# A change to a kernel

A Trainium2 kernel in raw Bass. Each change is traced through the code before it is run; then its result is given, and at the end why.

## The inputs

The reference program's inputs, by name, type and shape:

~~~text
x: float32 [64, 32, 512]
ctx_512: float32 [64, 257, 256]
L0_xattn_Wq: float32 [512, 512]
L0_xattn_Wkv: float32 [1024, 256]
L0_xattn_Wo: float32 [512, 512]
L0_attn_wq: float32 [512, 512]
L0_attn_w_down: float32 [512, 256]
L0_attn_wk_up: float32 [256, 512]
L0_attn_wv_up: float32 [256, 512]
L0_attn_wo: float32 [512, 512]
L0_ffn_Wr: float32 [512, 8]
L0_ffn_W1: float32 [8, 512, 768]
L0_ffn_W2: float32 [8, 768, 512]
L0_ffn_W3: float32 [8, 512, 768]
~~~

## The kernel

This version passes the check below. Parts that the changes do not touch are left out, as marked.

~~~python
from contextlib import ExitStack
import numpy as np
import concourse.bass as bass
from concourse import mybir
from concourse.alu_op_type import AluOpType as ALU
F32 = mybir.dt.float32
F32R = mybir.dt.float32r
I32 = mybir.dt.int32
U32 = mybir.dt.uint32
ACT = mybir.ActivationFunctionType
AX_X = mybir.AxisListType.X
P = 128
# ... lines 13 to 56 left out
def cross_attention(nc, x_in, ctx_in, Wq, Wkv, Wo, x_res, ident, quad_mask, vlast_dram, ahead):
    n_tile = x_res.shape[1]
    C = x_res.shape[2]
    B, NK, L = ctx_in.shape
    KC = C // P
    KL = L // P
    NQ = C // P
    HD = 32
    BT = P // HD
    CH = 2
# ... lines 67 to 70 left out
    with ExitStack() as ctx:
        def sb(name, shape, dt=F32):
            return ctx.enter_context(nc.sbuf_tensor(name, shape, dt))
        def sem(name):
            return ctx.enter_context(nc.semaphore(name))
# ... lines 76 to 93 left out
        def statistics(dve, i):
# ... lines 95 to 99 left out
            dve.tensor_scalar(mv[:, 1:2], mv[:, 1:2], EPS, None, ALU.add).then_inc(v_ln, 1)
# ... lines 101 to 110 left out
        with ExitStack() as setup:
            def sbs(name, shape, dt=F32):
                return setup.enter_context(nc.sbuf_tensor(name, shape, dt))
# ... lines 114 to 121 left out
            lo_done = setup.enter_context(nc.semaphore("w_lo"))
# ... lines 123 to 135 left out
            with nc.Block() as block:
# ... lines 137 to 185 left out
                def _(act):
                    for n, (_load, blocks, (hi, _lo), width) in enumerate(jobs):
                        act.wait_ge(turned, n + 1)
                        act.copy(hi, psum[n % 6][:, 0:len(blocks) * width]).then_inc(hi_done, 1)
                    act.wait_ge(turned, len(jobs) + 1)
                    act.copy(Kl_hi[:].rearrange("p m b -> p (m b)"), psum[6][:, 0:NQ * B]).then_inc(hi_done, 1)
                    act.wait_ge(turned, len(jobs) + 2)
                    act.copy(vl_hi[:], psum[7][0:B, :]).then_inc(hi_done, 1)
                @block.vector
                def _(dve):
# ... lines 196 to 198 left out
                    for n, (_load, blocks, (hi, lo), width) in enumerate(jobs[:n_split]):
                        dve.wait_ge(hi_done, n + 1)
                        dve.tensor_tensor(lo, psum[n % 6][:, 0:len(blocks) * width], hi.bitcast(F32),
                                          ALU.subtract).then_inc(lo_done, 1)
                    dve.wait_ge(hi_done, len(jobs) + 1)
                    dve.tensor_tensor(Kl_lo[:].rearrange("p m b -> p (m b)"), psum[6][:, 0:NQ * B],
                                      Kl_hi[:].bitcast(F32).rearrange("p m b -> p (m b)"),
                                      ALU.subtract).then_inc(lo_done, 1)
                    dve.wait_ge(hi_done, len(jobs) + 2)
                    dve.tensor_tensor(vl_lo[:], psum[7][0:B, :], vl_hi[:].bitcast(F32), ALU.subtract).then_inc(lo_done, 1)
# ... lines 209 to 211 left out
        V = sb("V", [P, 2, CH, C])
        Pr = sb("Pr", [P, NQ, KW])
        p_last = sb("p_last", [P, LAST_ROWS // NQ, NQ])
        PT = sb("PT", [P, CH, NQ, P])
# ... lines 216 to 221 left out
        xnT = sb("xnT", [P, KC, P])
# ... lines 223 to 239 left out
        with nc.Block() as block:
# ... lines 241 to 375 left out
            def own_heads(eng, i, j, hhs, done, pe_first):
                for hh in hhs:
                    r = slice(hh * HD, (hh + 1) * HD)
                    src = bank_o[r, :].rearrange("p (m q) -> p m q", m=NQ)[:, :, hh * HD:(hh + 1) * HD]
# ... lines 380 to 383 left out
            def _(act):
                def z_hi(s):
                    act.wait_ge(pe_T, s + 1)
                    act.copy(zT_hi[:].rearrange("p k c q -> p (k c q)"), bank_misc[:]).then_inc(a_T, 1)
                def x_out(i):
                    act.wait_ge(pe_X, i + 1)
                    act.copy(xnT[:].rearrange("p k q -> p (k q)"), bank_misc[:]).then_inc(a_X, 1)
# ... lines 391 to 401 left out
                def pt_out(s):
                    act.wait_ge(pe_PT, 2 * s + 2)
                    act.copy(PT[:, 1].rearrange("p m q -> p (m q)"), bank_pt[1][:]).then_inc(a_PT, 1)
                    act.wait_ge(pe_PL, s + 1)
                    need(act, g_PL, s)
                    act.copy(pl_parts[:], bank_o[0:LAST_ROWS, 0:P]).then_inc(a_PL, 1)
                def ot_hi(i):
                    act.wait_ge(a_O, BT * i + BT)
                    act.wait_ge(v_O, BT * i + BT)
                    act.copy(OT_hi[:], OT[:]).then_inc(a_OT, 1)
# ... lines 412 to 420 left out
                def body(i, first, last):
                    for j in range(BT):
# ... lines 423 to 432 left out
                        for c in range(CH):
                            act.wait_ge(pe_V, 2 * s + c + 1)
                            act.copy(V[:, j % 2, c, :], bank_kv[c][:]).then_inc(a_V, 1)
# ... lines 436 to 458 left out
            def _(dve):
                def z_lo(s):
                    dve.wait_ge(a_T, s + 1)
                    dve.tensor_tensor(zT_lo[:].rearrange("p k c q -> p (k c q)"), bank_misc[:],
                                      zT_hi[:].bitcast(F32).rearrange("p k c q -> p (k c q)"),
                                      ALU.subtract).then_inc(v_T, 1)
                def spread_lo(i):
                    dve.wait_ge(a_Qh, i + 1)
                    for hh in range(4):
                        r = slice(hh * HD, (hh + 1) * HD)
                        op = dve.tensor_tensor(Q_lo[r, :, :, r], Qp[r, :].rearrange("p (m b t) -> p m b t", m=NQ, b=BT),
                                               Q_hi[r, :, :, r].bitcast(F32), ALU.subtract)
                    op.then_inc(v_Q, 1)
                def pt_out(s, i, j):
                    dve.wait_ge(pe_PT, 2 * s + 1)
                    need(dve, pe_O, s)
                    dve.tensor_copy(PT[:, 0].rearrange("p m q -> p (m q)"), bank_pt[0][:]).then_inc(v_PT, 1)
# ... lines 476 to 479 left out
                    dve.tensor_tensor(pl_parts[low, :], bank_o[low, 0:P], pl_parts[low, :].bitcast(F32),
                                      ALU.subtract).then_inc(v_PL, 1)
                def ot_lo(i):
                    dve.wait_ge(a_OT, i + 1)
                    dve.tensor_tensor(OT_lo[:], OT[:], OT_hi[:].bitcast(F32), ALU.subtract).then_inc(v_OT, 1)
# ... lines 485 to 489 left out
                def add_residual(i):
                    dve.wait_ge(pe_OP, i + 1)
                    dve.tensor_tensor(x_res[:, i, :], bank_misc[:], x_res[:, i, :], ALU.add).then_inc(v_OP, 1)
# ... lines 493 to 495 left out
                def body(i, first, last):
                    for j in range(BT):
# ... lines 498 to 501 left out
                        for h in range(2):
                            dve.wait_ge(a_K, 2 * s + h + 1)
                            dve.tensor_tensor(K_lo[:, 2 * h:2 * h + 2, 0:LAST],
                                              bank_kv[h][:].rearrange("p (m q) -> p m q", m=2),
                                              K_hi[:, 2 * h:2 * h + 2, 0:LAST].bitcast(F32),
                                              ALU.subtract).then_inc(v_K, 1)
# ... lines 508 to 569 left out
    def done(self, op, name):
        assert self.names[self.next] == name, (name, self.names[self.next])
        self.next = (self.next + 1) % len(self.names)
        return op.then_inc(self.sem, 1)
    def wait(self, eng, i, name):
        need(eng, self.sem, len(self.names) * i + self.names.index(name) + 1)
def statistics(dve, steps, i, suffix, x, st6, mv, waiter):
    dve.memset(waiter[:], 0.0)
    steps.done(dve.bn_stats(st6[:], x), "stats" + suffix)
    steps.wait(dve, i, "stats" + suffix)
    dve.memset(waiter[:], 0.0)
    steps.done(dve.bn_aggr(mv[:], st6[:]), "aggr" + suffix)
    steps.wait(dve, i, "aggr" + suffix)
    steps.done(dve.tensor_scalar(mv[:, 1:2], mv[:, 1:2], EPS, None, ALU.add), "eps" + suffix)
def normalise(dve, steps, pool_steps, i, suffix, x, mv, rstd, out):
    pool_steps.wait(dve, i, "rstd" + suffix)
    steps.done(dve.tensor_scalar(out[:], x, mv[:, 0:1], rstd[:], ALU.subtract, ALU.mult), "xn" + suffix)
class SelfAttentionWeights:
    def __init__(self, nc, ctx, wq, w_down, wk_up, wv_up, wo, Wr, rope):
        def sb(name, shape):
            return ctx.enter_context(nc.sbuf_tensor(name, shape, F32))
        def rows(name, w):
            return sb(name, [P, w.shape[0] // P, w.shape[1]])
        self.q, self.down, self.k, self.v, self.o = (rows(*a) for a in (
            ("sa_wq", wq), ("sa_down", w_down), ("sa_wk", wk_up), ("sa_wv", wv_up), ("sa_wo", wo)))
        self.router = rows("sa_wr", Wr)
        self.rope = sb("rope_t", [P, 2, rope.shape[1] // 2])
        self.got = ctx.enter_context(nc.semaphore("sa_w_got"))
        self.loads = [(dst, src.rearrange("(k p) c -> p k c", p=P)) for dst, src in (
            (self.q, wq), (self.down, w_down), (self.k, wk_up), (self.v, wv_up), (self.o, wo), (self.router, Wr))]
        self.loads.append((self.rope, rope.rearrange("p (a d) -> p a d", a=2)))
    def load(self, sp):
        for dst, src in self.loads:
            sp.dma_start(dst[:], src).then_inc(self.got, 16)
    def wait(self, eng):
        eng.wait_ge(self.got, 16 * len(self.loads))
def self_attention_and_routing(nc, w, x_res, ident, xs_dram,
                               gate_w, row_all, pick_all, count, region, Tlen):
    n_tile, C = x_res.shape[1], x_res.shape[2]
    E = w.router.shape[2]
    L = w.down.shape[2]
    KC, KL, NQ, HD, BT = C // P, L // P, C // P, 32, P // Tlen
    NH = C // HD
    SCALE = HD ** -0.5
    assert HD == Tlen
    with ExitStack() as ctx:
        def sb(name, shape, dt=F32):
            return ctx.enter_context(nc.sbuf_tensor(name, shape, dt))
        def steps(name, names):
            return Steps(ctx.enter_context(nc.semaphore(name)), names)
        Wdown, Wg, rope_t = w.down, w.router, w.rope
        Wq_hi, Wq_lo = sb("sa_wq_hi", [P, KC, C], F32R), sb("sa_wq_lo", [P, KC, C], F32R)
# ... lines 622 to 628 stand in the diff
        start8 = sb("start8", [P, E])
        mhalf = sb("sa_mhalf", [P, 1])
        xn, xnT = sb("sa_xn", [P, C]), sb("sa_xnT", [P, KC, P])
        xT_hi, xT_lo = sb("sa_xT_hi", [P, KC, P], F32R), sb("sa_xT_lo", [P, KC, P], F32R)
        latT_hi, latT_lo = sb("latT_hi", [P, KL, P], F32R), sb("latT_lo", [P, KL, P], F32R)
        qraw, kraw = sb("qraw", [P, C]), sb("kraw", [P, C])
        part_cos, part_sin = sb("part_cos", [P, C]), sb("part_sin", [P, C])
        qr, kr = sb("qr", [P, C]), sb("kr", [P, C])
        Vt = sb("Vt", [P, C])
        Qd = sb("Qd", [P, NQ, BT, P])
        KT = sb("sa_KT", [P, NQ, P])
# ... lines 640 to 643 left out
        xn2, xn2T = sb("xn2", [P, C]), sb("xn2T", [P, KC, P])
# ... lines 645 to 647 left out
        lg, cand = sb("lg", [P, E]), sb("cand", [P, E])
        oh = sb("oh", [P, 2, E])
        best, top = sb("best", [P, 2]), sb("top", [P, 2])
        both, dest = sb("both", [P, E]), sb("dest", [P, E])
        prod, posf = sb("prod", [P, 2, E]), sb("posf", [P, 2])
        idx = sb("idx", [P, 2], U32)
        dl, ex = sb("dl", [P, 1]), sb("ex", [P, 2])
        bank = [ctx.enter_context(nc.psum_tensor(f"sa_bank{i}", [P, 512], F32)) for i in range(8)]
# ... lines 656 to 664 stand in the diff
        vC = steps("vC", "pt ov0 ov1 ov2 ov3 add")
        vD = steps("vD", "stats2 aggr2 eps2 xn2 lg top0 eq0 best0 oh0 less top1 eq1 best1 oh1 both dl e1 w0 w1 "
                         "dest prod pos idx cnt")
        gD = steps("gD", "rstd2")
        def has(i, k):
            return not isinstance(i, int) or i + k < n_tile
        def tiles(eng, body):
            for i in range(2):
                body(i)
            with eng.Fori(2, n_tile - 2) as i:
# ... lines 675 to 680 stand in the diff
            @block.tensor
# ... lines 682 to 700 stand in the diff
                    for m in range(KL):
                        for k in range(KC):
                            mm = pe.matmul(bank[2][:, m * P:(m + 1) * P], Wdown[:, k, m * P:(m + 1) * P],
                                           xnT[:, k, :], start=(k == 0), stop=(k == KC - 1))
                    pA.done(mm, "lat")
                def A_up(i, b, hi, lo, name):
                    for k in range(KL):
                        mm = product(pe, bank[b][:], (latT_hi[:, k, :], latT_lo[:, k, :]), (hi[:, k, :], lo[:, k, :]),
                                     k == 0, k == KL - 1)
                    pA.done(mm, name)
                def A_k(i):
                    aA.wait(pe, i, "latT")
                    vA.wait(pe, i, "latT")
# ... lines 714 to 731 stand in the diff
                        aA.wait(pe, i + 2, "kraw")
                    vD.wait(pe, i, "both")
# ... lines 734 to 763 stand in the diff
                    for m in range(NQ):
                        for b in range(BT):
                            at = (m * BT + b) * Tlen
                            mm = pe.matmul(bank[4][:, at:at + Tlen], Qd[:, m, b, :],
# ... lines 768 to 793 stand in the diff
                    if has(i, 1):
                        aA.wait(pe, i + 1, "qraw")
                    if isinstance(i, int) and i == 0:
                        pe.wait_ge(w_lo, 4)
                    for m in range(NQ):
                        mm = product(pe, bank[1][:], (OT_hi[:, m, :], OT_lo[:, m, :]), (Wo_hi[:, m, :], Wo_lo[:, m, :]),
                                     m == 0, m == NQ - 1)
                    pO.done(mm, "OP")
                tiles(pe, body)
                C_turn(n_tile - 1)
                C_gate(n_tile - 1)
                C_rank(n_tile - 1)
            def own(copy, dst, src, parts):
                for q in parts:
                    op = copy(dst(q), src(q))
                return op
            rows = [slice(q * HD, (q + 1) * HD) for q in range(4)]
            def split_q(copy, parts):
                return own(copy, lambda q: Qd[rows[q], :, :, rows[q]],
                           lambda q: bank[4][rows[q], :].rearrange("p (m b t) -> p m b t", m=NQ, b=BT), parts)
            def split_p(copy, parts):
                return own(copy, lambda q: PTd[rows[q], :, q, :],
                           lambda q: bank[5][rows[q], :].rearrange("p (m q) -> p m q", m=NQ), parts)
# ... lines 817 to 823 stand in the diff
                    return bank[b][:, 0:n].rearrange("p (k q) -> p k q", q=P)
                def weights_hi(n):
# ... lines 826 to 836 stand in the diff
                    aA.done(act.copy(qraw[:], bank[1][:]), "qraw")
                def A_lat(i):
                    pA.wait(act, i, "lat")
                    pA.wait(act, i - 1, "V")
                    aA.done(act.copy(latT_hi[:], out(2, L)), "latT")
                def A_kraw(i):
                    pA.wait(act, i, "K")
                    gA.wait(act, i - 1, "k2")
                    aA.done(act.copy(kraw[:], bank[2][:]), "kraw")
                def A_v(i):
                    pA.wait(act, i, "V")
                    pC.wait(act, i - 1, "PV3")
                    aV.done(act.copy(Vt[:], bank[3][:]), "V")
                def D_turn(i):
                    pD.wait(act, i, "XT2")
                    aD.done(act.copy(xn2T[:], out(0)), "xt2")
                def D_weight(i):
# ... lines 854 to 896 stand in the diff
                D_turn(n_tile - 1)
                D_weight(n_tile - 1)
            @block.vector
            def _(dve):
                def weights_lo(n):
                    raw, hi, lo = split_weights[n]
                    dve.wait_ge(w_hi, n + 1)
                    dve.tensor_tensor(flat(lo), flat(raw), flat(hi).bitcast(F32), ALU.subtract).then_inc(w_lo, 1)
# ... lines 905 to 916 stand in the diff
                    need(dve, sent, 32 * i)
# ... lines 918 to 924 stand in the diff
                        vD.wait(dve, i, f"top{n}")
                        vD.done(dve.scalar_tensor_tensor(cand[:], lg[:], top[:, n:n + 1], rank8[:],
                                                         ALU.is_equal, ALU.mult), f"eq{n}")
                        vD.wait(dve, i, f"eq{n}")
                        vD.done(dve.tensor_reduce(best[:, n:n + 1], cand[:], AX_X, ALU.max), f"best{n}")
                        vD.wait(dve, i, f"best{n}")
                        vD.done(dve.tensor_scalar(oh[:, n, :], rank8[:], best[:, n:n + 1], None, ALU.is_equal), f"oh{n}")
                        vD.wait(dve, i, f"oh{n}")
                        if n == 0:
                            vD.done(dve.scalar_tensor_tensor(lg[:], oh[:, 0, :], -3e38, lg[:], ALU.mult, ALU.add), "less")
                    vD.done(dve.tensor_tensor(both[:], oh[:, 0, :], oh[:, 1, :], ALU.add), "both")
                    vD.done(dve.tensor_tensor(dl[:], top[:, 1:2], top[:, 0:1], ALU.subtract), "dl")
                def D_place(i):
                    aD.wait(dve, i, "ew")
                    vD.done(dve.tensor_scalar(ex[:, 1:2], ex[:, 0:1], 1.0, None, ALU.add), "e1")
                    vD.wait(dve, i, "e1")
                    vD.done(dve.reciprocal(gate_w[:, i, 0:1], ex[:, 1:2]), "w0")
                    vD.wait(dve, i, "w0")
                    vD.done(dve.tensor_tensor(gate_w[:, i, 1:2], ex[:, 0:1], gate_w[:, i, 0:1], ALU.mult), "w1")
                    pD.wait(dve, i, "R")
                    vD.done(dve.tensor_tensor(dest[:], bank[2][:, 0:E], count[:], ALU.add), "dest")
                    vD.wait(dve, i, "dest")
                    vD.done(dve.tensor_tensor(prod[:], oh[:], dest[:].unsqueeze(1).to_broadcast([P, 2, E]), ALU.mult), "prod")
                    vD.wait(dve, i, "prod")
                    vD.done(dve.tensor_reduce(posf[:], prod[:], AX_X, ALU.add), "pos")
                    vD.wait(dve, i, "pos")
                    need(dve, sent, 32 * i)
                    dve.tensor_copy(row_all[:, i, :], posf[:])
                    dve.tensor_copy(pick_all[:, i, :], oh[:].rearrange("p n e -> p (n e)"))
                    vD.done(dve.tensor_copy(idx[:], posf[:]), "idx")
                    vD.done(dve.tensor_tensor(count[:], bank[2][:, E:2 * E], count[:], ALU.add), "cnt")
                    vD.wait(dve, i, "cnt")
# ... lines 957 to 974 stand in the diff
                        A_stats(i + 2)
                    pB.wait(dve, i, "S")
                    group = "p (g k) -> p g k"
                    vB.done(dve.tensor_reduce(mx[:], bank[4][:].rearrange(group, k=Tlen), AX_X, ALU.max), "mx")
                    vB.wait(dve, i, "mx")
# ... lines 980 to 985 stand in the diff
                        A_lat(i + 1)
                    vB.wait(dve, i, "sum")
                    vB.done(dve.reciprocal(ri[:], sm[:]), "rec")
# ... lines 989 to 1000 stand in the diff
                            op = dve.tensor_tensor(head_out(OT_lo, m, q), head_in(m, q), head_out(OT_hi, m, q).bitcast(F32),
                                                   ALU.subtract)
# ... lines 1003 to 1008 stand in the diff
                    D_stats(i)
                tiles(dve, body)
                D_norm(n_tile - 1)
                D_choose(n_tile - 1)
                D_place(n_tile - 1)
            @block.gpsimd
            def _(pool):
                pool.memset(mhalf[:], -0.5).then_inc(c_set, 1)
                pool.memset(ones[:], 1.0).then_inc(c_set, 1)
                pool.wait_ge(c_set, 2)
                def power(steps_in, steps_out, i, suffix, mv_, rstd_):
# ... lines 1020 to 1034 stand in the diff
                    pair = "p (h f e) -> p h f e"
                    for e in range(2):
                        op = pool.tensor_tensor(
                            part_sin[:].rearrange(pair, h=NH, e=2)[:, :, :, e],
                            src[:].rearrange(pair, h=NH, e=2)[:, :, :, 1 - e],
                            rope_t[:, 1, :].rearrange("p (f e) -> p f e", e=2)[:, :, e].unsqueeze(1)
                            .to_broadcast([P, NH, HD // 2]), ALU.mult)
# ... lines 1042 to 1048 stand in the diff
                    for n in range(2):
                        pool.indirect_dma_start(xs_dram, bass.IndirectOffsetOnAxis(ap=idx[:, n:n + 1], axis=0),
# ... lines 1051 to 1057 stand in the diff
                          allow_small_or_imprecise_dtypes=True).then_inc(c_set, 1)
                pool.iota(start8[:], pattern=[[region, E]], base=0, channel_multiplier=0,
                          allow_small_or_imprecise_dtypes=True).then_inc(c_set, 1)
                pool.wait_ge(c_set, 6)
                pool.tensor_copy(count[:], start8[:]).then_inc(c_set, 1)
# ... lines 1063 to 1080 stand in the diff
                tiles(pool, body)
                send(n_tile - 1)
                pool.wait_ge(sent, 32 * n_tile)
def tile_table(nc, xs_dram, count, row_all, pick_all, table, pos_all, E, n_work, rows, region, most):
    with ExitStack() as ctx:
        def sb(name, shape, dt=F32):
            return ctx.enter_context(nc.sbuf_tensor(name, shape, dt))
        n_step = most // rows
        n_pick = pick_all.shape[1] * 2
        zeros = sb("zeros", [P, rows // P, xs_dram.shape[1]])
# ... lines 1091 to 1097 left out
        ek, first, used, d1, d2, d3 = (sb(n, [P, n_work]) for n in ("t_ek", "t_first", "t_used", "t_d1", "t_d2", "t_d3"))
# ... lines 1099 to 1104 left out
        with nc.Block() as block:
            @block.gpsimd
            def _(pool):
                pool.iota(start[:], pattern=[[region, E]], base=0, channel_multiplier=0, **imprecise).then_inc(cs, 1)
                pool.iota(level[:], pattern=[[rows, n_step]], base=0, channel_multiplier=0, **imprecise).then_inc(cs, 1)
# ... lines 1110 to 1116 left out
            def _(dve):
# ... lines 1118 to 1126 left out
                chain(dve.tensor_tensor(n_row[:], count[:], start[:], ALU.subtract))
                chain(dve.tensor_tensor(cmp[:], n_row[:].unsqueeze(2).to_broadcast([P, E, n_step]),
                                        level[:].unsqueeze(1).to_broadcast([P, E, n_step]), ALU.is_gt))
                chain(dve.tensor_reduce(n_t[:], cmp[:], AX_X, ALU.add))
                chain(dve.tensor_tensor(trip[:], each_e(n_t, E), upto[:], ALU.mult))
                chain(dve.tensor_reduce(incl[:], trip[:], AX_X, ALU.add))
                chain(dve.tensor_tensor(past[:], each_e(incl, n_work),
                                        ks[:].unsqueeze(2).to_broadcast([P, n_work, E]), ALU.is_le))
                chain(dve.tensor_reduce(ek[:], past[:], AX_X, ALU.add))
                chain(dve.tensor_tensor(pastv[:], past[:], each_e(incl, n_work), ALU.mult))
                chain(dve.tensor_reduce(first[:], pastv[:], AX_X, ALU.max))
                chain(dve.tensor_scalar(used[:], ek[:], float(E), None, ALU.is_lt))
                chain(dve.tensor_tensor(d1[:], ks[:], first[:], ALU.subtract))
                chain(dve.tensor_tensor(d2[:], d1[:], used[:], ALU.mult))
                chain(dve.tensor_scalar(d1[:], d2[:], float(rows), None, ALU.mult))
                chain(dve.scalar_tensor_tensor(d3[:], ek[:], float(region), d1[:], ALU.mult, ALU.add))
# ... lines 1143 to 1145 left out
                chain(dve.tensor_tensor(shift[:], incl[:], n_t[:], ALU.subtract))
                chain(dve.tensor_scalar(shift[:], shift[:], float(rows), None, ALU.mult))
                chain(dve.tensor_tensor(shift[:], shift[:], start[:], ALU.subtract))
                chain(dve.tensor_tensor(moved[:], pick_all[:].rearrange("p i (n e) -> p (i n) e", e=E),
                                        each_e(shift, n_pick), ALU.mult))
                chain(dve.tensor_reduce(move[:], moved[:], AX_X, ALU.add))
                chain(dve.tensor_tensor(pos_all[:].rearrange("p i n -> p (i n)"),
                                        row_all[:].rearrange("p i n -> p (i n)"), move[:], ALU.add))
            @block.sync
            def _(sp):
                sp.wait_ge(cs, 6)
                sp.dma_start(xs_dram[E * region:E * region + rows, :]
                             .rearrange("(c p) w -> p c w", p=P), zeros[:]).then_inc(z, 16)
                sp.wait_ge(v, 1)
                for e in range(E):
                    at = sp.value_load(end_row[0:1, e:e + 1], min_val=e * region, max_val=e * region + most)
                    sp.dma_start(xs_dram[bass.ds(at, rows), :].rearrange("(c p) w -> p c w", p=P), zeros[:]).then_inc(z, 16)
                sp.wait_ge(z, 16 * (E + 1))
def experts(nc, W1, W3, W2, xs_dram, ys_dram, table, n_work, rows, ident):
    E, C, H = W1.shape
    KC, NH = C // P, H // P
    PAIR = 2
    NS = NH // PAIR
    CH = rows // P
    W = PAIR * P
    n_rows = xs_dram.shape[0]
    with ExitStack() as ctx:
        def sb(name, shape, dt=F32):
            return ctx.enter_context(nc.sbuf_tensor(name, shape, dt))
        def steps(name, names):
            return Steps(ctx.enter_context(nc.semaphore(name)), names)
        raw13, raw2 = sb("raw13", [P, NS, 2, KC, W]), sb("raw2", [P, NS, PAIR, C])
        hi13, lo13 = sb("hi13", [P, NS, 2, KC, W], F32R), sb("lo13", [P, NS, 2, KC, W], F32R)
        hi2, lo2 = sb("hi2", [P, NS, PAIR, C], F32R), sb("lo2", [P, NS, PAIR, C], F32R)
        xg = sb("xg", [P, CH, C])
        xT_hi, xT_lo = sb("xT_hi", [P, KC, rows], F32R), sb("xT_lo", [P, KC, rows], F32R)
        sl, af = sb("sl", [P, 2, rows]), sb("af", [P, 2, rows])
        a_hi, a_lo = sb("a_hi", [P, 2, rows], F32R), sb("a_lo", [P, 2, rows], F32R)
        ysb = sb("ysb", [P, CH, C])
        bank = [ctx.enter_context(nc.psum_tensor(f"mo_bank{i}", [P, 512], F32)) for i in range(6)]
        bank_hg, bank_y, bank_x = bank[0:2], bank[2:4], bank[4:6]
# ... lines 1187 to 1189 left out
        pM = steps("pM", "HG0 HG1 Y0 HG2 Y1 HG3 Y2 HG4 Y3 HG5 Y4 Y5")
        pX = steps("pX", "XT")
        pieces = [(c, q) for c in range(NS) for q in range(3)]
        aM, aX = steps("aM", "s0 s1 s2 s3 s4 s5 y"), steps("aX", "x0 x1")
        aW, vW = (steps(n, " ".join(f"p{c}{q}" for c, q in pieces)) for n in ("aW", "vW"))
        vM, vX = steps("vM", " ".join(f"m{j} h{j} a{j}" for j in range(NH)) + " y"), steps("vX", "x0 x1")
# ... lines 1196 to 1201 left out
        with nc.Block() as block:
            @block.sync
            def _(sp):
                def load(k):
                    e = sp.value_load(table[0:1, 0, bass.ds(k, 1)], min_val=0, max_val=E - 1)
                    row = sp.value_load(table[0:1, 1, bass.ds(k, 1)], min_val=0, max_val=n_rows - rows)
                    pX.wait(sp, k - 1, "XT")
                    sp.dma_start(xg[:], xs_dram[bass.ds(row, rows), :].rearrange("(c p) w -> p c w", p=P)).then_inc(x_got, 16)
                    for c in range(NS):
                        vW.wait(sp, k - 1, f"p{c}2")
                        for a, src in enumerate((W1, W3)):
                            sp.dma_start(raw13[:, c, a], src[bass.ds(e, 1), :, c * W:(c + 1) * W]
# ... lines 1214 to 1216 left out
                def store(k):
                    aM.wait(sp, k, "y")
                    vM.wait(sp, k, "y")
                    sp.dma_start(ys_dram[bass.ds(k * rows, rows), :].rearrange("(c p) w -> p c w", p=P), ysb[:]).then_inc(y_put, 16)
# ... lines 1221 to 1228 left out
            def _(pe):
                def turn(k):
                    pe.wait_ge(x_got, 16 * k + 16)
                    aX.wait(pe, k - 1, "x1")
                    vX.wait(pe, k - 1, "x1")
                    for c in range(CH):
                        for q in range(KC):
                            mm = pe.transpose(bank_x[c][:, q * P:(q + 1) * P], xg[:, c, q * P:(q + 1) * P], ident[:])
                    pX.done(mm, "XT")
                def hg(k, j):
                    c, o = j // PAIR, (j % PAIR) * P
                    if j == 0:
                        aX.wait(pe, k, "x1")
                        vX.wait(pe, k, "x1")
# ... lines 1243 to 1247 left out
                    for a in range(2):
                        for q in range(KC):
                            mm = product(pe, bank_hg[j % 2][:, a * rows:(a + 1) * rows],
                                         (hi13[:, c, a, q, o:o + P], lo13[:, c, a, q, o:o + P]),
                                         (xT_hi[:, q, :], xT_lo[:, q, :]), q == 0, q == KC - 1)
# ... lines 1253 to 1277 left out
            def _(act):
                def split(k, c, q):
                    raw, hi, _lo = part(c, q)
# ... lines 1281 to 1283 left out
                def x_hi(k):
                    if not (isinstance(k, int) and k == 0):
                        pM.wait(act, k - 1, f"HG{NH - 1}")
                    pX.wait(act, k, "XT")
# ... lines 1288 to 1315 left out
            def _(dve):
                def split(k, c, q):
                    raw, hi, lo = part(c, q)
                    aW.wait(dve, k, f"p{c}{q}")
                    vW.done(dve.tensor_tensor(lo, raw, hi.bitcast(F32), ALU.subtract), f"p{c}{q}")
                def x_lo(k):
                    for c in range(CH):
                        aX.wait(dve, k, f"x{c}")
                        vX.done(dve.tensor_tensor(xT_lo[:, :, c * P:(c + 1) * P],
                                                  bank_x[c][:].rearrange("p (k q) -> p k q", q=P),
                                                  xT_hi[:, :, c * P:(c + 1) * P].bitcast(F32), ALU.subtract), f"x{c}")
# ... lines 1327 to 1355 left out
def combine(nc, x_res, ys_dram, gate_w, pos_all, out):
    n_tile, C = x_res.shape[1], x_res.shape[2]
    U = 4
    with ExitStack() as ctx:
        def sb(name, shape, dt=F32):
            return ctx.enter_context(nc.sbuf_tensor(name, shape, dt))
# ... lines 1362 to 1372 left out
        with nc.Block() as block:
            @block.gpsimd
            def _(pool):
                pool.memset(one[:], 1.0).then_inc(c_set, 1)
                pool.wait_ge(c_set, 1)
                def body(g, first, last):
                    for u in range(U):
# ... lines 1380 to 1382 left out
                        pool.tensor_tensor(carrier[:], one[:], one[:], ALU.add).then_inc(carried, 1)
# ... lines 1384 to 1415 left out
def perceiver_block(nc, x, ctx_512, xWq, xWkv, xWo, wq, w_down, wk_up, wv_up, wo, Wr, W1, W2, W3, rope, out):
    B, T, C = x.shape
    E = Wr.shape[1]
    n_tok = B * T
    n_tile = n_tok // P
    rows = 2 * P
# ... lines 1422 to 1426 left out
    with ExitStack() as ctx:
        def sb(name, shape, dt=F32):
            return ctx.enter_context(nc.sbuf_tensor(name, shape, dt))
# ... lines 1430 to 1447 left out
def kernel(**inputs):
# ... lines 1449 to 1458 left out
    B, T, C = inputs['x'].shape
# ... lines 1460 to 1464 left out
~~~

## The check

Each version is built for the chip and then run in the instruction-level simulator with its race detector on. The run must end, and the outputs must be finite and agree with the reference within bounds. A version can fail by a data race, a semaphore race, a deadlock, NaN or inf, wrong values, a read of memory that it has not written, or a refusal by the build. The simulator fills memory that was never written with NaN and refuses most reads of bytes that still belong to an earlier tile.

## Change 1, to the kernel above

~~~diff
--- before.py
+++ after.py
@@ -622,7 +622,7 @@
         Wk_hi, Wk_lo = sb("sa_wk_hi", [P, KL, C], F32R), sb("sa_wk_lo", [P, KL, C], F32R)
         Wv_hi, Wv_lo = sb("sa_wv_hi", [P, KL, C], F32R), sb("sa_wv_lo", [P, KL, C], F32R)
         Wo_hi, Wo_lo = sb("sa_wo_hi", [P, KC, C], F32R), sb("sa_wo_lo", [P, KC, C], F32R)
-        split_weights = [(w.q, Wq_hi, Wq_lo), (w.k, Wk_hi, Wk_lo), (w.v, Wv_hi, Wv_lo), (w.o, Wo_hi, Wo_lo)]
+        split_weights = [(w.k, Wk_hi, Wk_lo), (w.q, Wq_hi, Wq_lo), (w.v, Wv_hi, Wv_lo), (w.o, Wo_hi, Wo_lo)]
         below = sb("below", [P, P])
         ones = sb("ones", [P, P])
         rank8 = sb("rank8", [P, E])
@@ -656,9 +656,10 @@
         c_set = ctx.enter_context(nc.semaphore("sa_c_set"))
         w_hi, w_lo = ctx.enter_context(nc.semaphore("sa_w_hi")), ctx.enter_context(nc.semaphore("sa_w_lo"))
         sent = ctx.enter_context(nc.semaphore("rows_sent"))
-        pA, aA, aV, vA = steps("pA", "XT Q lat K V"), steps("aA", "xnT hi qraw latT kraw"), steps("aV", "V"), steps("vA", "latT")
+        pX, aX, vX = steps("pX", "XT"), steps("aX", "xnT hi"), steps("vX", "lo")
+        pA, aA, aV, vA = steps("pA", "lat K Q V"), steps("aA", "latT kraw qraw"), steps("aV", "V"), steps("vA", "latT")
         vL, gL = steps("vL", "stats aggr eps xn"), steps("gL", "rstd")
-        gA, gX = steps("gA", "q1 q2 qr k1 k2 kr"), steps("gX", "lo")
+        gA = steps("gA", "k1 k2 kr q1 q2 qr")
         pB, aB, vB = steps("pB", "QT KT S"), steps("aB", "q kt exp"), steps("vB", "q mx sub sum rec prob")
         pC, pO, pD = steps("pC", "PT PV0 PV1 PV2 PV3"), steps("pO", "OP"), steps("pD", "XT2 G R")
         aC, aD = steps("aC", "pt ov0 ov1 ov2 ov3"), steps("aD", "xt2 ew")
@@ -675,6 +676,7 @@
                 body(i)
             for i in range(n_tile - 2, n_tile):
                 body(i)
+        bank_pv = [bank[b] for b in (6, 7, 4, 5)]
         def flat(t):
             return t[:].rearrange("p k c -> p (k c)")
         with nc.Block() as block:
@@ -682,19 +684,21 @@
             def _(pe):
                 def A_turn(i):
                     vL.wait(pe, i, "xn")
-                    aA.wait(pe, i - 1, "xnT")
-                    vD.wait(pe, i - 3, "lg")
+                    aX.wait(pe, i - 1, "xnT")
+                    aD.wait(pe, i - 3, "xt2")
                     for k in range(KC):
                         mm = pe.transpose(bank[0][:, k * P:(k + 1) * P], xn[:, k * P:(k + 1) * P], ident[:])
-                    pA.done(mm, "XT")
-                def A_q(i):
-                    aA.wait(pe, i, "hi")
-                    gX.wait(pe, i, "lo")
-                    vC.wait(pe, i - 2, "add")
-                    for k in range(KC):
+                    pX.done(mm, "XT")
+                def A_q(i, half):
+                    if half == 0:
+                        aX.wait(pe, i, "hi")
+                        vX.wait(pe, i, "lo")
+                        vC.wait(pe, i - 2, "add")
+                    for k in range(half * KC // 2, (half + 1) * KC // 2):
                         mm = product(pe, bank[1][:], (xT_hi[:, k, :], xT_lo[:, k, :]), (Wq_hi[:, k, :], Wq_lo[:, k, :]),
                                      k == 0, k == KC - 1)
-                    pA.done(mm, "Q")
+                    if half == 1:
+                        pA.done(mm, "Q")
                 def A_lat(i):
                     aA.wait(pe, i - 1, "kraw")
                     vD.wait(pe, i - 3, "cnt")
@@ -714,18 +718,21 @@
                     A_up(i, 2, Wk_hi, Wk_lo, "K")
                 def A_v(i):
                     aV.wait(pe, i - 1, "V")
+                    vD.wait(pe, i - 2, "lg")
                     A_up(i, 3, Wv_hi, Wv_lo, "V")
                 def C_turn(i):
                     vD.wait(pe, i, "xn2")
                     if has(i, 2):
-                        aA.wait(pe, i + 2, "xnT")
+                        aX.wait(pe, i + 2, "xnT")
                     for k in range(KC):
                         mm = pe.transpose(bank[0][:, k * P:(k + 1) * P], xn2[:, k * P:(k + 1) * P], ident[:])
                     pD.done(mm, "XT2")
                 def C_gate(i):
                     aD.wait(pe, i, "xt2")
+                    if has(i, 1):
+                        aV.wait(pe, i + 1, "V")
                     for k in range(KC):
-                        mm = pe.matmul(bank[0][:, 0:E], xn2T[:, k, :], Wg[:, k, :], start=(k == 0), stop=(k == KC - 1))
+                        mm = pe.matmul(bank[3][:, 0:E], xn2T[:, k, :], Wg[:, k, :], start=(k == 0), stop=(k == KC - 1))
                     pD.done(mm, "G")
                 def C_rank(i):
                     if has(i, 2):
@@ -734,30 +741,29 @@
                     pe.matmul(bank[2][:, 0:E], below[:], both[:], start=True, stop=True)
                     pD.done(pe.matmul(bank[2][:, E:2 * E], ones[:], both[:], start=True, stop=True), "R")
                 A_turn(0)
+                A_lat(0)
+                A_turn(1)
                 pe.wait_ge(w_lo, 1)
-                A_q(0)
-                A_lat(0)
+                A_k(0)
+                pe.wait_ge(w_lo, 2)
+                A_q(0, 0)
+                A_q(0, 1)
                 pe.wait_ge(w_lo, 3)
-                A_k(0)
                 A_v(0)
-                A_turn(1)
                 def body(i):
                     behind = not (isinstance(i, int) and i == 0)
                     gA.wait(pe, i, "qr")
-                    aB.wait(pe, i - 1, "exp")
+                    vC.wait(pe, i - 1, "ov2")
                     for m in range(NQ):
                         mm = pe.transpose(bank[4][:, m * P:(m + 1) * P], qr[:, m * P:(m + 1) * P], ident[:])
                     pB.done(mm, "QT")
                     gA.wait(pe, i, "kr")
-                    aC.wait(pe, i - 1, "pt")
-                    vC.wait(pe, i - 1, "pt")
+                    vC.wait(pe, i - 1, "ov3")
                     for m in range(NQ):
                         mm = pe.transpose(bank[5][:, m * P:(m + 1) * P], kr[:, m * P:(m + 1) * P], ident[:])
                     pB.done(mm, "KT")
                     if has(i, 1):
-                        A_q(i + 1)
-                    if behind:
-                        C_turn(i - 1)
+                        A_q(i + 1, 0)
                     aB.wait(pe, i, "q")
                     vB.wait(pe, i, "q")
                     aB.wait(pe, i, "kt")
@@ -768,26 +774,31 @@
                                            KT[:, m, b * Tlen:(b + 1) * Tlen], start=True, stop=True)
                     pB.done(mm, "S")
                     if behind:
-                        C_gate(i - 1)
+                        C_turn(i - 1)
                     if has(i, 1):
                         A_lat(i + 1)
+                    if behind:
+                        C_gate(i - 1)
+                    if has(i, 2):
+                        A_turn(i + 2)
+                    if has(i, 1):
                         A_k(i + 1)
                     vB.wait(pe, i, "prob")
                     for m in range(NQ):
                         mm = pe.transpose(bank[5][:, m * P:(m + 1) * P], Pm[:, m, :], ident[:])
                     pC.done(mm, "PT")
                     if has(i, 1):
-                        A_v(i + 1)
+                        A_q(i + 1, 1)
                     aV.wait(pe, i, "V")
                     aC.wait(pe, i, "pt")
                     vC.wait(pe, i, "pt")
                     for m in range(NQ):
-                        vC.wait(pe, i if m > 1 else i - 1, f"ov{(m - 2) % NQ}")
-                        mm = pe.matmul(bank[6 + m % 2][:], Vt[:, m * P:(m + 1) * P],
+                        vC.wait(pe, i - 1, f"ov{m}")
+                        mm = pe.matmul(bank_pv[m][:], Vt[:, m * P:(m + 1) * P],
                                        PTd[:, m].rearrange("p b q -> p (b q)"), start=True, stop=True)
                         pC.done(mm, f"PV{m}")
-                    if has(i, 2):
-                        A_turn(i + 2)
+                    if has(i, 1):
+                        A_v(i + 1)
                     if behind:
                         C_rank(i - 1)
                     vC.wait(pe, i, "ov3")
@@ -817,7 +828,7 @@
             def head_out(t, m, q):
                 return t[rows[q], m, :].rearrange("p (b t) -> p b t", b=BT)
             def head_in(m, q):
-                return bank[6 + m % 2][rows[q], :].rearrange("p (b q) -> p b q", b=BT)[:, :, rows[q]]
+                return bank_pv[m][rows[q], :].rearrange("p (b q) -> p b q", b=BT)[:, :, rows[q]]
             @block.scalar
             def _(act):
                 def out(b, n=C):
@@ -826,11 +837,14 @@
                     raw, hi, _lo = split_weights[n]
                     act.copy(flat(hi), flat(raw)).then_inc(w_hi, 1)
                 def A_xnT(i):
-                    pA.wait(act, i, "XT")
-                    gX.wait(act, i - 1, "lo")
-                    aA.done(act.copy(xnT[:], out(0)), "xnT")
-                    aA.wait(act, i, "xnT")
-                    aA.done(act.copy(xT_hi[:], xnT[:]), "hi")
+                    pX.wait(act, i, "XT")
+                    pA.wait(act, i - 1, "lat")
+                    vX.wait(act, i - 1, "lo")
+                    aX.done(act.copy(xnT[:], out(0)), "xnT")
+                def A_hi(i):
+                    aX.wait(act, i, "xnT")
+                    pA.wait(act, i - 1, "Q")
+                    aX.done(act.copy(xT_hi[:], xnT[:]), "hi")
                 def A_qraw(i):
                     pA.wait(act, i, "Q")
                     gA.wait(act, i - 1, "q2")
@@ -854,43 +868,48 @@
                     vD.wait(act, i, "dl")
                     aD.done(act.activation(ex[:, 0:1], dl[:], ACT.Exp), "ew")
                 w.wait(act)
+                A_xnT(0)
                 weights_hi(0)
-                A_xnT(0)
+                A_lat(0)
+                A_hi(0)
                 weights_hi(1)
+                A_xnT(1)
+                A_kraw(0)
                 weights_hi(2)
                 A_qraw(0)
-                A_lat(0)
-                A_kraw(0)
                 A_v(0)
-                A_xnT(1)
+                A_hi(1)
                 weights_hi(3)
                 act.wait_ge(c_set, 8)
                 def body(i):
                     behind = not (isinstance(i, int) and i == 0)
                     pB.wait(act, i, "QT")
-                    aB.done(split_q(act.copy, (0, 1, 2)), "q")
+                    aB.done(split_q(act.copy, (0, 1)), "q")
                     pB.wait(act, i, "KT")
                     aB.done(act.copy(KT[:], out(5)), "kt")
-                    if has(i, 1):
-                        A_qraw(i + 1)
                     if behind:
                         D_turn(i - 1)
                     vB.wait(act, i, "sub")
                     aB.done(act.activation(Ex[:], Ex[:], ACT.Exp, scale=SCALE), "exp")
                     if has(i, 1):
                         A_lat(i + 1)
+                    if has(i, 2):
+                        A_xnT(i + 2)
+                    if has(i, 1):
                         A_kraw(i + 1)
                     pC.wait(act, i, "PT")
-                    aC.done(split_p(act.copy, (0, 1, 2)), "pt")
-                    if behind:
-                        D_weight(i - 1)
+                    aC.done(split_p(act.copy, (0, 1)), "pt")
+                    if has(i, 1):
+                        A_qraw(i + 1)
                     for m in range(NQ):
                         pC.wait(act, i, f"PV{m}")
                         if m == 0:
                             pO.wait(act, i - 1, "OP")
                         aC.done(own(act.copy, lambda q: head_out(OT_hi, m, q), lambda q: head_in(m, q), range(4)), f"ov{m}")
+                        if m == 1 and behind:
+                            D_weight(i - 1)
                     if has(i, 2):
-                        A_xnT(i + 2)
+                        A_hi(i + 2)
                     if has(i, 1):
                         A_v(i + 1)
                 tiles(act, body)
@@ -905,12 +924,15 @@
                 def A_stats(i):
                     statistics(dve, vL, i, "", x_res[:, i, :], st6, mv, waiter)
                 def A_norm(i):
-                    pA.wait(dve, i - 1, "XT")
+                    pX.wait(dve, i - 1, "XT")
                     normalise(dve, vL, gL, i, "", x_res[:, i, :], mv, rstd, xn)
                 def A_lat(i):
                     aA.wait(dve, i, "latT")
                     vA.done(dve.tensor_tensor(latT_lo[:], bank[2][:, 0:L].rearrange("p (k q) -> p k q", q=P),
                                               latT_hi[:].bitcast(F32), ALU.subtract), "latT")
+                def A_lo(i):
+                    aX.wait(dve, i, "hi")
+                    vX.done(dve.tensor_tensor(xT_lo[:], xnT[:], xT_hi[:].bitcast(F32), ALU.subtract), "lo")
                 def D_stats(i):
                     statistics(dve, vD, i, "2", x_res[:, i, :], st6b, mvb, waiter)
                 def D_norm(i):
@@ -918,7 +940,7 @@
                     normalise(dve, vD, gD, i, "2", x_res[:, i, :], mvb, rstdb, xn2)
                 def D_choose(i):
                     pD.wait(dve, i, "G")
-                    vD.done(dve.tensor_copy(lg[:], bank[0][:, 0:E]), "lg")
+                    vD.done(dve.tensor_copy(lg[:], bank[3][:, 0:E]), "lg")
                     for n in range(2):
                         vD.wait(dve, i, "less" if n else "lg")
                         vD.done(dve.tensor_reduce(top[:, n:n + 1], lg[:], AX_X, ALU.max), f"top{n}")
@@ -957,18 +979,20 @@
                 A_stats(0)
                 A_norm(0)
                 w.wait(dve)
-                weights_lo(0)
                 A_stats(1)
                 A_norm(1)
+                weights_lo(0)
+                A_lat(0)
+                A_lo(0)
                 weights_lo(1)
                 weights_lo(2)
-                A_lat(0)
+                A_lo(1)
                 weights_lo(3)
                 dve.wait_ge(c_set, 8)
                 def body(i):
                     behind = not (isinstance(i, int) and i == 0)
                     pB.wait(dve, i, "QT")
-                    vB.done(split_q(dve.tensor_copy, (3,)), "q")
+                    vB.done(split_q(dve.tensor_copy, (2, 3)), "q")
                     if behind:
                         D_norm(i - 1)
                     if has(i, 2):
@@ -980,6 +1004,8 @@
                     vB.wait(dve, i - 1, "prob")
                     vB.done(dve.tensor_tensor(Ex[:], bank[4][:].rearrange(group, k=Tlen),
                                               mx[:].unsqueeze(2).to_broadcast([P, NQ * BT, Tlen]), ALU.subtract), "sub")
+                    if has(i, 2):
+                        A_norm(i + 2)
                     aB.wait(dve, i, "exp")
                     vB.done(dve.tensor_reduce(sm[:], Ex[:], AX_X, ALU.add), "sum")
                     if has(i, 1):
@@ -989,12 +1015,10 @@
                     vB.wait(dve, i, "rec")
                     vB.done(dve.tensor_tensor(Pm[:].rearrange("p m (b k) -> p (m b) k", k=Tlen), Ex[:],
                                               ri[:].unsqueeze(2).to_broadcast([P, NQ * BT, Tlen]), ALU.mult), "prob")
-                    if has(i, 2):
-                        A_norm(i + 2)
+                    pC.wait(dve, i, "PT")
+                    vC.done(split_p(dve.tensor_copy, (2, 3)), "pt")
                     if behind:
                         D_choose(i - 1)
-                    pC.wait(dve, i, "PT")
-                    vC.done(split_p(dve.tensor_copy, (3,)), "pt")
                     for m in range(NQ):
                         aC.wait(dve, i, f"ov{m}")
                         for q in range(4):
@@ -1003,6 +1027,8 @@
                         vC.done(op, f"ov{m}")
                     if behind:
                         D_place(i - 1)
+                    if has(i, 2):
+                        A_lo(i + 2)
                     pO.wait(dve, i, "OP")
                     vC.done(dve.tensor_tensor(x_res[:, i, :], bank[1][:], x_res[:, i, :], ALU.add), "add")
                     vC.wait(dve, i, "add")
@@ -1020,15 +1046,12 @@
                     steps_in.wait(pool, i, "eps" + suffix)
                     steps_in.wait(pool, i - 1, "xn" + suffix)
                     steps_out.done(pool.tensor_tensor(rstd_[:], mv_[:, 1:2], mhalf[:], ALU.pow), "rstd" + suffix)
-                def x_lo(i):
-                    aA.wait(pool, i, "hi")
-                    gX.done(pool.tensor_tensor(xT_lo[:], xnT[:], xT_hi[:].bitcast(F32), ALU.subtract), "lo")
-                def rotate(i, src, out, name, used):
+                def rotate(i, name, src, out, out_name, used):
                     aA.wait(pool, i, name + "raw")
-                    if name == "q":
-                        gA.wait(pool, i - 1, "kr")
+                    if name == "k":
+                        gA.wait(pool, i - 1, "qr")
                     else:
-                        gA.wait(pool, i, "qr")
+                        gA.wait(pool, i, "kr")
                     heads = "p (h d) -> p h d"
                     gA.done(pool.tensor_tensor(part_cos[:].rearrange(heads, h=NH), src[:].rearrange(heads, h=NH),
                                                rope_t[:, 0, :].unsqueeze(1).to_broadcast([P, NH, HD]), ALU.mult), name + "1")
@@ -1042,7 +1065,7 @@
                     gA.done(op, name + "2")
                     gA.wait(pool, i, name + "2")
                     pB.wait(pool, i - 1, used)
-                    gA.done(pool.tensor_tensor(out[:], part_cos[:], part_sin[:], ALU.add), name + "r")
+                    gA.done(pool.tensor_tensor(out[:], part_cos[:], part_sin[:], ALU.add), out_name)
                 def send(i):
                     vD.wait(pool, i, "idx")
                     pool.tensor_tensor(carrier[:], mhalf[:], mhalf[:], ALU.add)
@@ -1051,7 +1074,6 @@
                                                 xn2[:], None).then_inc(sent, 16)
                 power(vL, gL, 0, "", mv, rstd)
                 power(vL, gL, 1, "", mv, rstd)
-                x_lo(0)
                 pool.memset(Qd[:], 0.0).then_inc(c_set, 1)
                 pool.memset(PTd[:], 0.0).then_inc(c_set, 1)
                 pool.iota(rank8[:], pattern=[[-1, E]], base=E, channel_multiplier=0,
@@ -1063,18 +1085,15 @@
                 pool.affine_select(out=below[:], in_=ones[:], compare_op=ALU.is_ge, fill=0.0, base=-1,
                                    pattern=[[1, P]], channel_multiplier=-1).then_inc(c_set, 1)
                 w.wait(pool)
-                rotate(0, qraw, qr, "q", "QT")
-                rotate(0, kraw, kr, "k", "KT")
-                x_lo(1)
+                rotate(0, "k", kraw, kr, "kr", "KT")
+                rotate(0, "q", qraw, qr, "qr", "QT")
                 pool.wait_ge(c_set, 8)
                 def body(i):
                     if has(i, 2):
                         power(vL, gL, i + 2, "", mv, rstd)
                     if has(i, 1):
-                        rotate(i + 1, qraw, qr, "q", "QT")
-                        rotate(i + 1, kraw, kr, "k", "KT")
-                    if has(i, 2):
-                        x_lo(i + 2)
+                        rotate(i + 1, "k", kraw, kr, "kr", "KT")
+                        rotate(i + 1, "q", qraw, qr, "qr", "QT")
                     if not (isinstance(i, int) and i == 0):
                         send(i - 1)
                     power(vD, gD, i, "2", mvb, rstdb)
~~~

### Trace

1. Hunks, in order.
- `split_weights`: k first, then q, v, o.
- Steps objects: new `pX`, `aX`, `vX`. `pA` becomes "lat K Q V", `aA` "latT kraw qraw", `gA` k before q. `gX` goes.
- `bank_pv` = banks 6, 7, 4, 5.
- PE helpers: `A_turn` has new waits, `A_q` is halved, `A_v` waits for `lg`, and `C_gate` moves to bank 3.
- PE prologue and body: reordered, with `A_lat(0)` directly after `A_turn(0)`.
- `head_in`: reads `bank_pv[m]`.
- ACT: `A_xnT` is split from `A_hi`; q and p quarters go 2/2; the order changes.
- DVE: `A_lo` is added (xT_lo), `lg` comes from bank 3, and the order changes.
- Pool: `x_lo` is removed and `rotate` runs k first.

2. Does each counter's name order match its engine's issue order? PE gives `pA` lat(0), K(0), Q(0), V(0), then in body 0 lat(1), K(1), Q(1) at half 1, V(1). ACT gives `aA` latT, kraw, qraw in the prologue and in the body. `aX` is xnT(0), hi(0), xnT(1), hi(1), then xnT(2), hi(2) in body 0. Pool runs k1 k2 kr q1 q2 qr. All match, so the asserts in `done` hold, and each counter has one incrementing engine.

3. Weight order: `w_lo` 1 is now Wk, 2 Wq, 3 Wv. PE waits 1 before `A_k(0)`, 2 before `A_q(0, 0)`, 3 before `A_v(0)`, and 4 before OP(0). Each product has its own pair ready.

4. Bank 1: half 0 of Q(i+1) starts before S(i), half 1 ends after PT(i). Between them PE writes banks 4, 0, 2, 3 and 5 only, so no start flag touches bank 1's bits. Q(2) half 0 in body 1 waits add(0), and OP(i) waits qraw(i+1). The bank is handed over properly.

5. Bank 4 now takes QT, S and PV2. QT(1) waits ov2(0). ov2 on DVE waits ACT's ov2, so both readers are done. S waits both q increments. PV2 comes after `vB.wait(pe, i, "prob")`, past mx and sub. Bank 5 takes KT, PT, PV3: KT(1) waits ov3(0), PT follows the kt wait made before S, and PV3 waits both pt increments. ACT takes quadrants 0 and 1, DVE 2 and 3; the Trainium skill's PSUM page says different quadrants of one bank may be accessed together. These closes hold for first, middle and last tiles.

6. Bank 0: body 2 has C_turn(1), which waits xnT(3), then A_turn(4), which waits xnT(3) and xt2(1). Bank 3: C_gate(1) waits V(2) copied out, and A_v(3) waits lg(1) and V(2). In the tail C_gate(n-1) has no next V, and V(n-1) was read before PV of that tile. Closed.

7. xT and xnT overwrites: `A_xnT(i)` waits lat(i-1) and lo(i-1). `A_hi(i)` waits Q(i-1); `A_lo(i)` waits hi(i) and so inherits that order. The write-after-read side is complete.

8. Is the read-after-write side of xnT complete for `A_lat`? Its only waits are `aA.wait(pe, i - 1, "kraw")` and `vD.wait(pe, i - 3, "cnt")`; the next printed line is `for m in range(KL)`. It reads `xnT[:, k, :]` with no wait of its own for "xnT". Before the change `A_q(0)` stood before it, with `aA.wait(pe, i, "hi")`, which covered the copy.

9. Steady trips: body 0 calls `A_q(1, 0)`, waiting hi(1), before `A_lat(1)`. Body i likewise waits hi(i+1) before lat(i+1), middle and last included. ACT's hi(i+1) follows xnT(i+1). Covered.

10. Prologue, tile 0: PE runs `A_turn(0)` (wait xn(0); the i-1 wait asks for nothing, its target 2·(-1)+0+1 being -1), four transposes into bank 0, `pX` to 1. Then `A_lat(0)`: the kraw target is 3·(-1)+1+1 = -1, and the cnt target is negative too. PE immediately issues a matmul reading `xnT[:, 0, :]`. The wait `aX.wait(pe, 0, "xnT")` sits in `A_turn(1)`, which comes after `A_lat(0)`.

11. Could ACT's write be ordered from the other side? ACT does `A_xnT(0)`: `pX.wait(act, 0, "XT")`, with the lat(-1) and lo(-1) waits empty, then `act.copy(xnT[:], out(0))` raising `aX` to 1. It starts only after the transposes complete, while PE proceeds at once to the matmul. No semaphore path links that copy to the lat(0) matmuls in either direction, and these are two independent engines.

12. A second gap in the same place: `A_lat(0)` also reads `Wdown`, the `sa_down` load. The printed PE lines have no `w.wait(pe)`; `pe.wait_ge(w_lo, 1)`, which inherited DVE's `w.wait(dve)`, now follows `A_lat(0)`. xn(0) on DVE precedes `w.wait(dve)`. Whether an earlier left-out block completes those loads is not printed, so this gap is only possible.

13. Deadlock check: body i's A_turn(i+2) needs xn(i+2), which DVE issues after sub(i), needing S(i), already issued. D_choose(i-1) needs G(i-1), issued before PT. ACT's hi(1) needs Q(0), which needs `w_lo` 2, from DVE's second `weights_lo`, which needs ACT's second split, earlier in ACT's stream. No cycle appears.

14. Weighing: the xnT(0) access is unordered on every schedule, at the first matmul of the self-attention latent. Stale or unwritten bytes there could also show as NaN, an unwritten read or wrong values, but the underlying fault is an unordered read and write that the race detector is meant to name. The rest of the reordering closes. The forecast is a data race on `sa_xnT` between ACT's copy and PE's lat(0) matmuls.

Verdict before the run: it fails with a data race (chance of passing: 4 in 100).

### Result

The version read memory that it had not written, or went out of bounds.

~~~text
RuntimeError: Attempt to read data for sbuf tensor sa_xnT (id: 80) accessed memory that's potentially conflicting with
  - Q_lo (line 73, 
~~~

## Trying a fix

Step 10 found it: `A_lat(0)` reads `sa_xnT` (id: 80) before ACT's first copy. Those bytes still carry `Q_lo`, allocated at line 73 in `cross_attention`, so the read is refused before a race is named. The message is cut after `(line 73, `.

~~~diff
--- before.py
+++ after.py
@@ -703,4 +703,5 @@
                     aA.wait(pe, i - 1, "kraw")
                     vD.wait(pe, i - 3, "cnt")
+                    aX.wait(pe, i, "xnT")
                     for m in range(KL):
                         for k in range(KC):
~~~

Every latent product now waits for its own `xnT` copy. ACT passes `w.wait(act)` before `A_xnT(0)`, so the same wait also orders the `Wdown` load from step 12. ACT needs only XT(0) and the loads there, so no cycle arises. Later trips already waited for hi(i+1), so their order stays the same. The remaining risk is a fault in the reordered banks that the early stop hid. Chance of passing: 88 in 100.

The patched version passed the check.

The run confirms that the single wait in `A_lat` cures the fault within the check; the patched version was not run on a chip. It gives up no valid overlap, since the product needs that copy, and every part of the change stays. On later trips the wait adds no order, as the forecast says. No run tested the `Wdown` loads alone; their order follows from ACT's `w.wait(act)`.

## Why change 1 failed

The deciding rule comes from the check: most reads of bytes that still belong to an earlier tile are refused, and this matmul's read was one of them. Such a read must therefore be ordered after the tensor's own write of the bytes that it reads. Before the change, `A_q(0)` stood in front of `A_lat(0)`, and its wait for "hi" protected the read.

A chip could be harmed: the Trainium skill's architecture page says engines run in parallel and synchronize only through semaphores, so the first latent product could use stale bytes.

The trace in hindsight. Steps 8, 10 and 11 reached the missing wait. Step 14 forecast the wrong kind of failure: it called the fault one "that the race detector is meant to name" and put the unwritten read among things that "could also show". It assumed that the race report comes first, without working out the contents of the bytes at that read.

The printed code and the check showed that those bytes need not yet be the tensor's own; only the message shows whose they were. The first writer waits for the transposes, while the first reader follows them directly on PE. The cross-attention tensors are entered in an earlier `ExitStack`.

Step 12's second gap, `Wdown` read without a load wait, is absent from the patched version.

To carry over. When a prologue is reordered so that a consumer loses an earlier call's wait, check the first trip separately, where previous-trip waits have targets of zero or less. If the unordered read is the buffer's first and its writer starts late, expect the unwritten or foreign bytes to be reported before a race.
